# A change to a kernel

A Trainium2 kernel in raw Bass. Each change is traced through the code before it is run; then its result is given, and at the end why.

## The inputs

From the reference program:

~~~python
kernel_name = 'mk_hybrid_d1_jaxref_r8_27d63e'
~~~

The reference program's inputs, by name, type and shape:

~~~text
L0_attn_a_x: float32 [1, 2048, 128]
L0_attn_a_qkv_w: float32 [384, 128]
L0_attn_a_qkv_b: float32 [384]
L0_attn_a_proj_w: float32 [128, 128]
L0_attn_a_proj_b: float32 [128]
L0_attn_b_w_qkv: float32 [384, 128]
L0_attn_b_w_proj: float32 [128, 128]
L0_attn_b_b_proj: float32 [128]
L0_ffn_W_r: float32 [128, 128]
L0_ffn_W_k: float32 [128, 128]
L0_ffn_W_v: float32 [128, 128]
L0_ffn_mu_r: float32 [128]
L0_ffn_mu_k: float32 [128]
~~~

## The kernel

This version passes the check below. Parts that the changes do not touch are left out, as marked.

~~~python
from contextlib import ExitStack
import concourse.bass as bass
from concourse import mybir
ALU = mybir.AluOpType
ACT = mybir.ActivationFunctionType
AX = mybir.AxisListType
F32 = mybir.dt.float32
BF16 = mybir.dt.bfloat16
P = 128
N = 2048
C = 128
H = 16
D = C // H
NT = N // P
CHUNKS = 4
TPC = NT // CHUNKS
CW = N // CHUNKS
QUADS = 4
HQ = H // QUADS
UNITS = CHUNKS * QUADS
STEPS = NT
LN_EPS = 1e-5
Z_EPS = 2.0 ** -23
SCALE = float(D) ** -0.5
SL = 64
S_MAX = 32
S_C = 40
SCORE_BANKS = 3
PROBS = 8
LEAD = STEPS + 3
B_PAIR = 0
B_RING = 4
B_OUT = 7
W_COLS = {}
# ... lines 35 to 37 left out
W_TOTAL = sum(n for _, n in W_COLS.values())
W_FIRST = 6 * C
K_COS, K_SIN, K_IDENT, K_BLOCK, K_TOTAL = 0, 64, 128, 256, 384
def ring_places(first, last):
    places, at = {}, 0
    for n in range(first, last + 1):
        for kt in range(STEPS):
            if kt == 4 and n % QUADS == 0 and n > 0:
                for i in range(3):
                    places[("att", n, i)] = at
                    at += 1
            if kt == 8 and n + 2 < UNITS:
                places[("queries", n + 2)] = at
                at += 1
            for h in range(HQ):
                places[("scores", n, kt, h)] = at
                at += 1
            if kt == 15 and n + 1 < UNITS:
                places[("stack", n + 1)] = at
                at += 1
    return places, at
def build(nc, x_in, w_in, k_in, out):
    ctx = ExitStack()
    with ctx:
        def sb(name, shape, dt):
            return ctx.enter_context(nc.sbuf_tensor(name, shape, dt))
        def sem(name):
            return ctx.enter_context(nc.semaphore(name))
        ps = ctx.enter_context(nc.psum_tensor("ps", [P, 8, 512], F32))
        w = sb("w", [P, W_TOTAL], F32)
        kc = sb("kc", [P, K_TOTAL], F32)
        identb = sb("identb", [P, P], BF16)
# ... lines 70 to 77 left out
        kb = sb("kb", [P, H // 2, N], BF16)
        vt = sb("vt", [P, NT, H, 32], F32)
        qa = sb("qa", [P, 2, HQ, CW], BF16)
        qb = sb("qb", [P, 2, 2, CW], BF16)
        mpart = sb("mpart", [P, 2, TPC, HQ, TPC], F32)
# ... lines 83 to 90 left out
        qn_rows = qn_raw[:, :].bitcast(BF16).rearrange("p (t s) -> p t s", t=NT)
        qk, rot, tmp = first[:, 0], first[:, 1], first[:, 2]
        probs = kn_raw[:, 0:PROBS * 512].rearrange("p (b n) -> p b n", b=PROBS)
        at = PROBS * 512
        ot = kn_raw[:, at:at + 2 * 512].rearrange("p (b n) -> p b n", b=2)
        at += 2 * 512
        attn = kn_raw[:, at:at + CW].rearrange("p (t c) -> p t c", t=TPC)
        at += CW
        attT = kn_raw[:, at:at + 512]
        def wcol(name, a=0, b=None):
            at, n = W_COLS[name]
            return w[:, at + a:at + (n if b is None else b)]
        ident = kc[:, K_IDENT:K_IDENT + P]
# ... lines 104 to 141 left out
        pair_s = sem("pair_ready")
        pair_used = sem("pair_used")
        max_s = sem("max_ready")
        ring_s = sem("ring_ready")
        ring_used = sem("ring_used")
# ... lines 147 to 149 left out
        attn_s = sem("attn_ready")
        proj_s = sem("proj_ready")
        x1_s = sem("x1_ready")
# ... lines 153 to 168 left out
        head_items, head_n = ring_places(0, 0)
        body_items, body_n = ring_places(1, QUADS)
        tail_items, _ = ring_places(3 * QUADS + 1, UNITS - 1)
        RING0 = 3
        assert (RING0 + head_n) % SCORE_BANKS == 0 and body_n % SCORE_BANKS == 0
        class Part:
            def __init__(self, first, last, items, start, c=0, per_c=0):
                self.first, self.last, self.items, self.start, self.c, self.per = first, last, items, start, c, per_c
            def unit(self, n, times=1, plus=0):
                if self.per:
                    return self.c * (QUADS * times) + (n * times + plus)
                return n * times + plus
            def ring(self, key, plus=1):
                v = self.start + self.items[key] + plus
                return self.c * self.per + v if self.per else v
            def bank(self, key):
                return B_RING + (self.start + self.items[key]) % SCORE_BANKS
            def a_step(self, n, kt):
                s = n * STEPS + kt + LEAD
                if not self.per and s >= UNITS * STEPS:
                    return None
                return s // STEPS, s % STEPS
            def more(self, n, k):
                return bool(self.per) or n + k < UNITS
            def chunk_tile(self, n, t):
                if self.per:
                    return self.c * TPC + (TPC * (n // QUADS) + t)
                return TPC * (n // QUADS) + t
        def attention(eng, step):
            for n in range(0, 1):
                for kt in range(STEPS):
                    step(Part(0, 0, head_items, RING0), n, kt)
            with eng.Fori(0, CHUNKS - 1) as c:
                part = Part(1, QUADS, body_items, RING0 + head_n, c, body_n)
                for n in range(1, QUADS + 1):
                    for kt in range(STEPS):
                        step(part, n, kt)
            start = RING0 + head_n + (CHUNKS - 1) * body_n
            part = Part(3 * QUADS + 1, UNITS - 1, tail_items, start)
            for n in range(3 * QUADS + 1, UNITS):
                for kt in range(STEPS):
                    step(part, n, kt)
            return part
        def before():
            return Part(0, 0, {("queries", 0): 0, ("queries", 1): 1, ("stack", 0): 2}, 0)
        @block.sync
        def _(sp):
            xv = x_in.rearrange("(t p) c -> p t c", p=P)
            ov = out.rearrange("(t p) c -> p t c", p=P)
            sp.dma_start(x[:, 0:TPC, :], xv[:, 0:TPC, :]).then_inc(x_in_s[0], 16)
            sp.dma_start(kc[:, :], k_in).then_inc(k_s, 16)
            sp.dma_start(w[:, 0:W_FIRST], w_in[:, 0:W_FIRST]).then_inc(w1_s, 16)
            for i in range(1, CHUNKS):
                sp.dma_start(x[:, i * TPC:(i + 1) * TPC, :], xv[:, i * TPC:(i + 1) * TPC, :]).then_inc(x_in_s[i], 16)
            sp.dma_start(w[:, W_FIRST:], w_in[:, W_FIRST:]).then_inc(w2_s, 16)
            for i in range(CHUNKS):
                sp.wait_ge(xf_s, CHUNKS + i + 1)
                sp.dma_start(ov[:, i * TPC:(i + 1) * TPC, :], x[:, i * TPC:(i + 1) * TPC, :]).then_inc(out_s, 16)
            sp.wait_ge(out_s, 16 * CHUNKS)
        @block.gpsimd
        def _(pool):
            pool.memset(neghalf[:, :], -0.5).then_inc(half_s, 1)
            for raw in (qn_raw, kn_raw):
                words = raw[:, :].rearrange("p (g s) -> p g s", s=SL // 2)
                pool.memset(words[:, :, S_MAX // 2:S_C // 2], 0.0)
                last = pool.memset(words[:, :, (S_C + 16) // 2:], 0.0)
            last.then_inc(ve_s, 1)
            pool.wait_ge(ve_s, 1)
            pool.memset(kn_raw[:, :].bitcast(BF16).rearrange("p (g s) -> p g s", s=SL)[:, :, S_MAX:S_MAX + 2],
                        1.0).then_inc(pads_s, 1)
            def root(q, links):
                pool.wait_ge(stats_s, q + 1)
                if q >= 1:
                    pool.wait_ge(rstd_s, q)
                pool.tensor_scalar(ve[:, :], mv[:, q % 2, :, 1], LN_EPS, None, ALU.add).then_inc(ve_s, 1)
                pool.wait_ge(ve_s, links)
                pool.tensor_tensor(rstd[:, q % 2, :], ve[:, :], neghalf[:, :], ALU.pow).then_inc(rstd_s, 1)
            pool.wait_ge(half_s, 1)
            root(0, 2)
            pool.memset(vt[:, 0:TPC, :, D:], 0.0)
            pool.memset(qa[:, 0, :, :].bitcast(F32), 0.0)
            root(1, 3)
            pool.memset(vt[:, TPC:2 * TPC, :, D:], 0.0)
            pool.memset(qa[:, 1, :, :].bitcast(F32), 0.0)
            root(2, 4)
            pool.memset(vt[:, 2 * TPC:3 * TPC, :, D:], 0.0)
            root(3, 5)
            pool.memset(vt[:, 3 * TPC:, :, D:], 0.0).then_inc(ve_s, 1)
            pool.wait_ge(ve_s, 6)
            pool.memset(vt[:, :, :, D:D + 1], 1.0).then_inc(pads_s, 1)
            for q in range(CHUNKS, 4 * CHUNKS):
                root(q, q + 3)
        @block.scalar
        def _(act):
            def store_ht(q, dst):
                act.wait_ge(xt_s, q + 1)
                act.activation(dst, ps[:, B_OUT, :], ACT.Copy).then_inc(ht_s, 1)
            def repeats(i):
                act.wait_ge(split_s, i + 1)
                t = slice(i * TPC, (i + 1) * TPC)
                q, k = qn[:, t, :, :], kn[:, t, :, :]
                for z, to, of in ((q, 8, 0), (q, 24, 16), (q, S_C, 0), (k, 16, 0), (k, 24, 8), (k, S_C + 8, 0)):
                    last = act.activation(z[:, :, :, to:to + D], z[:, :, :, of:of + D], ACT.Copy)
                last.then_inc(dups_s, 1)
            def store_keys(i):
                for j in range(4):
                    item = 4 * i + j
                    act.wait_ge(kt_s, item + 1)
                    src = ps[:, B_RING + item % SCORE_BANKS, :].bitcast(BF16).rearrange("p (a n) -> p a n", a=2)
                    cols = slice(i * CW, (i + 1) * CW)
                    act.activation(kb[:, 2 * j:2 * j + 2, cols], src, ACT.Copy).then_inc(kt_used, 1)
            for i in range(CHUNKS):
                store_ht(i, ht0[:, 1 + i * CW:1 + (i + 1) * CW])
# ... lines 282 to 285 left out
            repeats(CHUNKS - 1)
            store_keys(CHUNKS - 2)
            store_keys(CHUNKS - 1)
            def store_queries(part, n):
                act.wait_ge(ring_s, part.ring(("queries", n)))
                src = ps[:, part.bank(("queries", n)), :].bitcast(BF16).rearrange("p (a n) -> p a n", a=2)
                for odd in range(2):
                    rows = slice(SL * odd, SL * odd + SL)
                    last = act.activation(qa[rows, n % 2, odd:HQ:2, :], src[rows, :, :], ACT.Copy)
                last.then_inc(ring_used, 1)
            def store_stack(part, n):
                act.wait_ge(ring_s, part.ring(("stack", n)))
                src = ps[:, part.bank(("stack", n)), :].bitcast(BF16).rearrange("p (a n) -> p a n", a=2)
                act.activation(qb[:, n % 2, :, :], src, ACT.Copy).then_inc(ring_used, 1)
            def store_sums(part, n):
                act.wait_ge(pv_s, part.unit(n, STEPS, STEPS))
                act.activation(ot[:, n % 2, :], ps[:, B_OUT, :], ACT.Copy).then_inc(ot_s, 1)
            def step(part, n, kt):
                if kt == 4 and ("att", n, 0) in part.items:
                    for i, cols in enumerate((slice(0, 256), slice(256, 384), slice(384, 512))):
                        act.wait_ge(ring_s, part.ring(("att", n, i)))
                        act.activation(attT[:, cols], ps[:, part.bank(("att", n, i)), 0:cols.stop - cols.start],
                                       ACT.Copy).then_inc(ring_used, 1)
                if kt == 8 and part.more(n, 2):
                    store_queries(part, n + 2)
                for h in range(HQ):
                    key = ("scores", n, kt, h)
                    act.wait_ge(ring_s, part.ring(key))
                    j = (n * STEPS + kt) * HQ + h
                    if h == 0 and n * STEPS + kt >= PROBS // HQ:
                        act.wait_ge(pv_s, part.unit(n, STEPS, kt - PROBS // HQ + 1))
                    act.activation(probs[:, j % PROBS, :], ps[:, part.bank(key), :], ACT.Exp,
                                   scale=SCALE).then_inc(ring_used, 1)
                if kt == 0 and n >= 1:
                    store_sums(part, n - 1)
                if kt == STEPS - 1 and part.more(n, 1):
                    store_stack(part, n + 1)
            start = before()
            act.wait_ge(pads_s, 2)
            store_queries(start, 0)
            store_queries(start, 1)
            store_stack(start, 0)
            end = attention(act, step)
            store_sums(end, UNITS - 1)
            act.wait_ge(on_s, UNITS + 1)
            act.activation(attT, ps[:, B_RING, :], ACT.Copy).then_inc(ot_s, 1)
            def ffn(s, i):
                q = CHUNKS * s + i
# ... lines 334 to 345 left out
            def ht_tail(stage, i):
                dst = ht1 if stage % 2 == 0 else ht0
                store_ht(CHUNKS * (stage + 1) + i, dst[:, 1 + i * CW:1 + (i + 1) * CW])
# ... lines 349 to 375 left out
        def _(pe):
            pe.wait_ge(k_s, 16)
            pe.wait_ge(identb_s, 1)
            def turn_xn(q):
                pe.wait_ge(xn_s, q + 1)
                if q >= 1:
                    pe.wait_ge(ht_s, q)
                for t in range(TPC):
                    last = pe.transpose(ps[:, B_OUT, t * P:(t + 1) * P], xn[:, q % 2, t, :], ident)
                last.then_inc(xt_s, 1)
            def turn_keys(i):
                pe.wait_ge(dups_s, i + 1)
                if i == 0:
                    pe.wait_ge(pads_s, 1)
                for j in range(4):
                    item = 4 * i + j
                    if item >= SCORE_BANKS:
                        pe.wait_ge(kt_used, item - SCORE_BANKS + 1)
                    dst = ps[:, B_RING + item % SCORE_BANKS, :].bitcast(BF16)
                    for a in range(2):
                        for t in range(TPC):
                            pr = 2 * j + a
                            src = kn_rows[:, i * TPC + t, 2 * SL * pr:2 * SL * (pr + 1)]
                            at = a * CW + t * P
                            last = pe.transpose(dst[:, at:at + P], src, identb[:, :])
                    last.then_inc(kt_s, 1)
            for i in range(CHUNKS):
# ... lines 403 to 406 left out
                for t in range(TPC):
                    tile = i * TPC + t
                    if tile >= 4:
                        pe.wait_ge(qkv_used, tile - 3)
                    pe.matmul(ps[:, t, 0:3 * C], ht0[:, 1 + tile * P:1 + (tile + 1) * P], wcol("qkv"),
                              start=True, stop=True).then_inc(qkv_s, 1)
                if i >= 2:
                    turn_keys(i - 2)
            turn_keys(CHUNKS - 2)
            turn_keys(CHUNKS - 1)
            def turn_q(n, bank, tiles):
                dst = ps[:, bank, :].bitcast(BF16)
                pe.sem_inc(turns_begun, 1)
                for a in range(2):
                    for t in range(TPC):
                        h = SL * (HQ * (n % QUADS) + 2 * a)
                        last = pe.transpose(dst[:, a * CW + t * P:a * CW + (t + 1) * P],
                                            tiles(t)[:, h:h + 2 * SL], identb[:, :])
                last.then_inc(ring_s, 1)
            def turn_queries(part, n):
                pe.wait_ge(ring_used, part.ring(("queries", n), 1 - SCORE_BANKS))
                turn_q(n, part.bank(("queries", n)), lambda t: q_tile(part.chunk_tile(n, t)))
            def turn_stack(part, n):
                pe.wait_ge(ring_used, part.ring(("stack", n), 1 - SCORE_BANKS))
                pe.wait_ge(max_s, part.unit(n, 1, 1))
                turn_q(n, part.bank(("stack", n)), lambda t: q_tile(part.chunk_tile(n, t)))
            def q_tile(tile):
                return qn_rows[:, bass.ds(tile, 1), :].rearrange("p a s -> p (a s)")
            def max_scores(part, n, s, begin=False):
                t, j = divmod(s, TPC)
                g = n % QUADS
                for pr in range(2):
                    if not (begin and n == 0 and s == 0):
                        pe.wait_ge(pair_used, part.unit(n, 2 * STEPS, 2 * s + pr - 1))
                    for a in range(2):
                        last = pe.matmul(ps[:, B_PAIR + 2 * pr + a, :], qa[:, n % 2, 2 * pr + a, t * P:(t + 1) * P],
                                         kb[:, 2 * g + pr, j * CW:(j + 1) * CW], start=True, stop=True)
                    last.then_inc(pair_s, 1)
            def sums(part, n, kt):
                g = n % QUADS
                if kt == 0 and n >= 1:
                    pe.wait_ge(ot_s, part.unit(n, 1, 0))
                pe.wait_ge(ring_used, part.ring(("scores", n, kt, HQ - 1)))
                for h in range(HQ):
                    j = (n * STEPS + kt) * HQ + h
                    last = pe.matmul(ps[32 * h:32 * h + 32, B_OUT, :], vt[:, kt, HQ * g + h, :],
                                     probs[:, j % PROBS, :], start=(kt == 0), stop=(kt == STEPS - 1))
                last.then_inc(pv_s, 1)
            def turn_sums(part, n, pairs):
                pe.wait_ge(ot_s, part.unit(n, 1, 1))
                pe.wait_ge(pair_used, pairs)
                for t in range(TPC):
                    last = pe.transpose(ps[:, B_PAIR, t * P:(t + 1) * P], ot[:, n % 2, t * P:(t + 1) * P], ident)
                last.then_inc(on_s, 1)
            def step(part, n, kt):
                a = part.a_step(n, kt)
                if a is not None:
                    if kt == 3 and n >= 1:
                        pe.wait_ge(attn_s, part.unit(n, 1, 0))
                    if kt == 7 and n >= 1 and n % QUADS == 0:
                        pe.wait_ge(x1_s, part.unit(n, 1, 0) // QUADS if part.per else n // QUADS)
                    if a[1] == 0:
                        pe.wait_ge(ring_used, part.ring(("queries", a[0])) if ("queries", a[0]) in part.items
                                   else RING0 - 1)
                    max_scores(part, *a)
                if kt == 4 and n >= 1 and n % QUADS == 0:
                    turn_attn(part, n)
                if kt == 8 and part.more(n, 2):
                    turn_queries(part, n + 2)
                for h in range(HQ):
                    key = ("scores", n, kt, h)
                    free = part.ring(key, 1 - SCORE_BANKS)
                    if kt == 0 and h == 0:
                        pe.wait_ge(ring_used, part.ring(key, 0))
                    else:
                        pe.wait_ge(ring_used, free)
                    rows = slice(SL * (h % 2), SL * (h % 2) + SL)
                    pe.matmul(ps[:, part.bank(key), :], kb[rows, 2 * (n % QUADS) + h // 2, kt * P:(kt + 1) * P],
                              qb[rows, n % 2, h // 2, :], start=True, stop=True).then_inc(ring_s, 1)
                if kt >= 1:
                    sums(part, n, kt - 1)
                elif n > part.first:
                    sums(part, n - 1, STEPS - 1)
                elif n >= 1:
                    carried_sums(part, n)
                if kt == 2 and n >= 1:
                    s = n * STEPS + kt + LEAD
                    pairs = part.unit(n, 2 * STEPS, 2 * (kt + LEAD) + 1) if part.a_step(n, kt) else 2 * UNITS * STEPS
                    turn_sums(part, n - 1, pairs)
                if kt == 6 and n >= 1 and n % QUADS == 0:
                    project(part, n)
                if kt == STEPS - 1 and part.more(n, 1):
                    turn_stack(part, n + 1)
            def carried_sums(part, n):
                g = (n - 1) % QUADS
                pe.wait_ge(ring_used, part.ring(("scores", n, 0, 0), -1))
                for h in range(HQ):
                    j = ((n - 1) * STEPS + STEPS - 1) * HQ + h
                    last = pe.matmul(ps[32 * h:32 * h + 32, B_OUT, :], vt[:, STEPS - 1, HQ * g + h, :],
                                     probs[:, j % PROBS, :], start=False, stop=True)
                last.then_inc(pv_s, 1)
            def turn_attn(part, n):
                pe.wait_ge(attn_s, part.unit(n, 1, 0))
                for i, tiles in enumerate(((0, 1), (2,), (3,))):
                    pe.wait_ge(ring_used, part.ring(("att", n, i), 1 - SCORE_BANKS))
                    for j, t in enumerate(tiles):
                        last = pe.transpose(ps[:, part.bank(("att", n, i)), j * P:(j + 1) * P], attn[:, t, :], ident)
                    last.then_inc(ring_s, 1)
            def project(part, n):
                pe.wait_ge(ring_used, part.ring(("att", n, 2)))
                pe.wait_ge(pair_used, part.unit(n, 2 * STEPS, 2 * (6 + LEAD) + 1))
                for t in range(TPC):
                    last = pe.matmul(ps[:, B_PAIR, t * P:(t + 1) * P], attT[:, t * P:(t + 1) * P], wcol("proj"),
                                     start=True, stop=True)
                last.then_inc(proj_s, 1)
            start = before()
            pe.wait_ge(kt_used, 4 * CHUNKS)
            for n in range(2):
                turn_q(n, start.bank(("queries", n)), q_tile)
            pe.wait_ge(qkv_used, NT)
            for s in range(LEAD):
                if s % STEPS == 0:
                    pe.wait_ge(ring_used, s // STEPS + 1)
                max_scores(start, s // STEPS, s % STEPS, begin=True)
            pe.wait_ge(max_s, 1)
            turn_q(0, start.bank(("stack", 0)), q_tile)
            pe.wait_ge(pads_s, 2)
            pe.wait_ge(w2_s, 16)
            end = attention(pe, step)
            sums(end, UNITS - 1, STEPS - 1)
            pe.wait_ge(attn_s, UNITS - 1)
            turn_sums(end, UNITS - 1, 2 * UNITS * STEPS)
            pe.wait_ge(attn_s, UNITS)
            for t in range(TPC):
                last = pe.transpose(ps[:, B_RING, t * P:(t + 1) * P], attn[:, t, :], ident)
            last.then_inc(on_s, 1)
            pe.wait_ge(ot_s, UNITS + 1)
            for t in range(TPC):
                last = pe.matmul(ps[:, B_PAIR, t * P:(t + 1) * P], attT[:, t * P:(t + 1) * P], wcol("proj"),
                                 start=True, stop=True)
            last.then_inc(proj_s, 1)
            def natural(bank, groups, width=P):
                for t in range(TPC):
                    for m, (z, at, wt) in enumerate(groups):
                        last = pe.matmul(ps[:, bank, t * width:(t + 1) * width], z[:, at + t * P:at + (t + 1) * P],
                                         wt, start=(m == 0), stop=(m == len(groups) - 1))
                return last
            def ffn_rk(s, ht, i):
                q = CHUNKS * s + i
                b = 3 * (i % 2)
                pe.wait_ge(ht_s, CHUNKS * (1 + 2 * s) + i + 1)
                if q >= 2:
                    pe.wait_ge(ks_s, q - 1)
                natural(b, ((ht, 1 + i * CW, wmix[:, 0, :]), (ht, i * CW, wmix[:, 1, :]))).then_inc(r_s, 1)
                pe.matmul(ps[:, b + 1, :], wmix[:, 2, :], ht[:, 1 + i * CW:1 + (i + 1) * CW], start=True, stop=False)
                pe.matmul(ps[:, b + 1, :], wmix[:, 3, :], ht[:, i * CW:(i + 1) * CW], start=False,
                          stop=True).then_inc(kk_s, 1)
            def ffn_v(s, i):
                q = CHUNKS * s + i
                pe.wait_ge(ks_s, q + 1)
                if q >= 2:
                    pe.wait_ge(xf_s, q - 1)
                natural(2 + 3 * (i % 2), ((ks[:, i % 2, :], 0, wcol("v")),)).then_inc(v_s, 1)
# ... lines 570 to 602 left out
            def lin_out(i):
                if i >= 1:
                    pe.wait_ge(ln_s, i)
                for t in range(TPC):
                    last = pe.matmul(ps[:, t // 2, (t % 2) * 256:(t % 2) * 256 + C + H],
                                     qt[:, i * CW + t * P:i * CW + (t + 1) * P], ctxm, start=True, stop=True)
                last.then_inc(lo_s, 1)
            def lin_turn(i):
                pe.wait_ge(ln_s, i + 1)
                if i >= 2:
                    pe.wait_ge(lta_s, i - 1)
                for t in range(TPC):
                    last = pe.transpose(ps[:, 4 + i % 2, t * P:(t + 1) * P], at3[:, i % 2, t, :], ident)
                last.then_inc(lt_s, 1)
            def lin_proj(i):
                pe.wait_ge(lta_s, i + 1)
                if i >= 1:
                    pe.wait_ge(lx_s, i)
                natural(6, ((att3[:, i % 2, :], 0, wcol("lin_proj")),)).then_inc(lp_s, 1)
# ... lines 622 to 637 left out
        def _(dve):
            links = [0]
            def link(ins):
                links[0] += 1
                ins.then_inc(chain, 1)
                dve.wait_ge(chain, links[0])
            dve.wait_ge(k_s, 16)
            dve.tensor_copy(identb[:, :], ident).then_inc(identb_s, 1)
            def ln_stats(q, i):
                if q >= 1:
                    dve.wait_ge(stats_s, q)
                if q >= 2:
                    dve.wait_ge(xn_s, q - 1)
                for t in range(TPC):
                    ins = dve.bn_stats(stats[:, t, :], x[:, i * TPC + t, :])
                link(ins)
                for t in range(TPC):
                    ins = dve.bn_aggr(mv[:, q % 2, t, :], stats[:, t, :])
                ins.then_inc(stats_s, 1)
            def ln_apply(q, i):
                dve.wait_ge(rstd_s, q + 1)
                dve.wait_ge(stats_s, q + 1)
                if q >= 2:
                    dve.wait_ge(xt_s, q - 1)
                for t in range(TPC):
                    ins = dve.tensor_scalar(xn[:, q % 2, t, :], x[:, i * TPC + t, :], mv[:, q % 2, t, 0:1],
                                            rstd[:, q % 2, t:t + 1], ALU.subtract, ALU.mult)
                ins.then_inc(xn_s, 1)
            def qkv_store(i):
                if i == 0:
                    dve.wait_ge(w1_s, 16)
                for t in range(TPC):
                    tile = i * TPC + t
                    dve.wait_ge(qkv_s, tile + 1)
                    dve.tensor_tensor(qk[:, t, :], ps[:, t, 0:2 * C], wcol("qkv_b", 0, 2 * C), ALU.add)
                    ins = dve.tensor_tensor(vt[:, tile, :, 0:D], ps[:, t, 2 * C:3 * C].rearrange("p (h d) -> p h d", h=H),
                                            wcol("qkv_b", 2 * C, 3 * C).rearrange("p (h d) -> p h d", h=H), ALU.add)
                    ins.then_inc(qkv_used, 1)
                dve.wait_ge(qkv_used, (i + 1) * TPC)
# ... lines 677 to 691 left out
            def split(i):
                t = slice(i * TPC, (i + 1) * TPC)
                r = rot.rearrange("p t (z h d) -> p t z h d", z=2, h=H)
                q, k, qs, ks_ = r[:, :, 0], r[:, :, 1], qn[:, t], kn[:, t]
                dve.tensor_copy(qs[:, :, :, 0:D], q)
                link(dve.tensor_copy(ks_[:, :, :, 0:D], k))
                dve.tensor_tensor(q, q, qs[:, :, :, 0:D], ALU.subtract)
                link(dve.tensor_tensor(k, k, ks_[:, :, :, 0:D], ALU.subtract))
                dve.tensor_copy(qs[:, :, :, 16:16 + D], q)
                link(dve.tensor_copy(ks_[:, :, :, 8:8 + D], k))
                dve.tensor_tensor(qs[:, :, :, S_C + 8:S_C + 8 + D], q, qs[:, :, :, 16:16 + D], ALU.subtract)
                dve.tensor_tensor(ks_[:, :, :, S_C:S_C + D], k, ks_[:, :, :, 8:8 + D], ALU.subtract).then_inc(split_s, 1)
            def take_x(i):
                dve.wait_ge(x_in_s[i], 16)
                ln_stats(i, i)
# ... lines 707 to 716 left out
            link(dve.tensor_tensor(x[:, :, :], x[:, :, :], pb, ALU.add))
            def take_max(part, n, s):
                t, j = divmod(s, TPC)
                for pr in range(2):
                    dve.wait_ge(pair_s, part.unit(n, 2 * STEPS, 2 * s + pr + 1))
                    dve.tensor_reduce(mpart[:, n % 2, t, 2 * pr:2 * pr + 2, j], ps[:, B_PAIR + 2 * pr:B_PAIR + 2 * pr + 2, :],
                                      AX.X, ALU.max).then_inc(pair_used, 1)
            LINKS_PER_UNIT = 3
            def put_max(part, n):
                g = n % QUADS
                before_ = part.unit(n, LINKS_PER_UNIT, links[0] - (1 if n else 0))
                dve.wait_ge(pair_used, part.unit(n, 2 * STEPS, 2 * STEPS))
                dve.tensor_reduce(negm[:, :, :], mpart[:, n % 2], AX.X, ALU.max, negate=True).then_inc(chain, 1)
                dve.wait_ge(chain, before_ + 1)
                tiles = bass.ds(part.chunk_tile(n, 0), TPC)
                slot = qn[:, tiles, HQ * g:HQ * g + HQ, S_MAX]
                dve.tensor_copy(slot, negm[:, :, :]).then_inc(chain, 1)
                dve.wait_ge(chain, before_ + 2)
                dve.tensor_tensor(qn[:, tiles, HQ * g:HQ * g + HQ, S_MAX + 1], negm[:, :, :], slot,
                                  ALU.subtract).then_inc(max_s, 1)
            def scale_sums(part, n):
                g = n % QUADS
                dve.wait_ge(on_s, part.unit(n, 1, 1))
                v = ps[:, B_PAIR, :].rearrange("p (t h s) -> p t h s", t=TPC, h=HQ)
                dve.reciprocal(rsum[:, :, :], v[:, :, :, D]).then_inc(chain, 1)
                ahead = min(n + 2, UNITS) if not part.per else None
                if ahead is not None:
                    dve.wait_ge(chain, links[0] + 2 * ahead + n + 1)
                else:
                    dve.wait_ge(chain, part.unit(n, LINKS_PER_UNIT, links[0] + 5))
                out_ = attn[:, :, 32 * g:32 * g + 32].rearrange(
                    "p t (h d) -> p t h d", h=HQ)
                dve.tensor_tensor(out_, v[:, :, :, 0:D], rsum[:, :, :].unsqueeze(3).broadcast_to([P, TPC, HQ, D]),
                                  ALU.mult).then_inc(attn_s, 1)
            def add_proj(part, n):
                dve.wait_ge(proj_s, part.unit(n, 1, 0) // QUADS if part.per else n // QUADS)
                tiles = x[:, bass.ds(part.chunk_tile(n, -TPC), TPC), :]
                dve.tensor_tensor(tiles, tiles, ps[:, B_PAIR, :].rearrange("p (t c) -> p t c", t=TPC),
                                  ALU.add).then_inc(x1_s, 1)
            def step(part, n, kt):
                a = part.a_step(n, kt)
                if a is not None:
                    take_max(part, *a)
                    if a[1] == STEPS - 1:
                        put_max(part, a[0])
                if kt == 2 and n >= 1:
                    scale_sums(part, n - 1)
                if kt == 6 and n >= 1 and n % QUADS == 0:
                    add_proj(part, n)
            start = before()
            for s in range(LEAD):
# ... lines 768 to 775 left out
            dve.tensor_tensor(tiles, tiles, ps[:, B_PAIR, :].rearrange("p (t c) -> p t c", t=TPC),
                              ALU.add).then_inc(x1_s, 1)
            dve.wait_ge(x1_s, CHUNKS)
            link(dve.tensor_scalar(onem, wcol("mu"), -1.0, 1.0, ALU.mult, ALU.add))
            for m, name in enumerate(("r", "k")):
# ... lines 781 to 785 left out
            def ffn_add(s, i):
                q = CHUNKS * s + i
                t = slice(i * TPC, (i + 1) * TPC)
                dve.wait_ge(sg_s, q + 1)
                dve.wait_ge(v_s, q + 1)
                link(dve.tensor_tensor(vs, ps[:, 2 + 3 * (i % 2), :], sg[:, i % 2, :], ALU.mult))
                dve.tensor_tensor(x[:, t, :], x[:, t, :], vs.rearrange("p (t c) -> p t c", t=TPC),
                                  ALU.add).then_inc(xf_s, 1)
                dve.wait_ge(xf_s, q + 1)
# ... lines 795 to 813 left out
            def lin_scale(i):
                dve.wait_ge(lo_s, i + 1)
                if i >= 2:
                    dve.wait_ge(lt_s, i - 1)
                v = ps[:, 0:2, :].rearrange("p b (t c) -> p (b t) c", t=2)
                link(dve.tensor_scalar(zz[:, 0], v[:, :, C:C + H], Z_EPS, None, ALU.add))
                link(dve.reciprocal(zz[:, 1], zz[:, 0]))
                dve.tensor_tensor(at3[:, i % 2].rearrange("p t (h d) -> p t h d", h=H),
                                  v[:, :, 0:C].rearrange("p t (h d) -> p t h d", h=H),
                                  zz[:, 1].unsqueeze(3).broadcast_to([P, TPC, H, D]), ALU.mult).then_inc(ln_s, 1)
            def lin_add(i):
                t = slice(i * TPC, (i + 1) * TPC)
                dve.wait_ge(lp_s, i + 1)
                dve.tensor_tensor(x[:, t, :], x[:, t, :], ps[:, 6, :].rearrange("p (t c) -> p t c", t=TPC),
                                  ALU.add).then_inc(lx_s, 1)
                dve.wait_ge(lx_s, i + 1)
                ln_stats(3 * CHUNKS + i, i)
# ... lines 831 to 838 left out
def rope_tables():
    import numpy as np
    inv = (np.float32(1.0) / np.float32(10000.0) ** (np.arange(0, D, 2, dtype=np.float32) / np.float32(D))).astype(np.float32)
    freqs = (np.arange(N, dtype=np.float32)[:, None] * inv[None, :]).astype(np.float32)
    def lay(z):
        return z.astype(np.float32).reshape(NT, P, D // 2).transpose(1, 0, 2).reshape(P, NT * D // 2)
    return lay(np.cos(freqs.astype(np.float64))), lay(np.sin(freqs.astype(np.float64)))
def kernel(**inputs):
# ... lines 847 to 850 left out
    def rows(v):
        return np.broadcast_to(v[None, :], (P, v.shape[0]))
# ... lines 853 to 866 left out
    args = [nc.dram_tensor(n, a.shape, mybir.dt.from_np(a.dtype), kind="ExternalInput").ap() for n, a in arrays.items()]
    out = nc.dram_tensor("out_dram", (N, C), F32, kind="ExternalOutput").ap()
# ... lines 869 to 872 left out
~~~

## The check

Each version is built for the chip and then run in the instruction-level simulator with its race detector on. The run must end, and the outputs must be finite and agree with the reference within bounds. A version can fail by a data race, a semaphore race, a deadlock, NaN or inf, wrong values, a read of memory that it has not written, or a refusal by the build. The simulator fills memory that was never written with NaN and refuses most reads of bytes that still belong to an earlier tile. The race detector takes semaphore waits and drains, with what follows from them, as order. Queue order serves between TensorE's matmuls and transposes, except in the row-tile case below; on another engine it does not order a compute instruction's write after an earlier compute instruction's read, whatever the distance. It also counts as data races, when nothing orders them, two engines on one PSUM bank and 32-partition quadrant, reads included; two matmuls from different row tiles of one tiling mode into one bank and quadrant; and two Pool instructions in which different Q7 cores both read or both write the same 16 partitions, the cores being counted from each operand's start partition. A wait on an engine's compute instruction covers its earlier compute instructions. Most reads of SBUF or PSUM bytes last written under another tensor's name are refused, padding included.

## Change 1, to the kernel above

~~~diff
--- before.py
+++ after.py
@@ -28,6 +28,11 @@
 SCORE_BANKS = 3
 PROBS = 8
 LEAD = STEPS + 3
+SUMS_STEP = 2
+ATT_STEP = 4
+PROJ_STEP = 6
+QUERY_STEPS = (8, 10)
+STACK_STEP = 14
 B_PAIR = 0
 B_RING = 4
 B_OUT = 7
@@ -42,20 +47,19 @@
     places, at = {}, 0
     for n in range(first, last + 1):
         for kt in range(STEPS):
-            if kt == 4 and n % QUADS == 0 and n > 0:
-                for i in range(3):
-                    places[("att", n, i)] = at
-                    at += 1
-            if kt == 8 and n + 2 < UNITS:
-                places[("queries", n + 2)] = at
-                at += 1
-            for h in range(HQ):
-                places[("scores", n, kt, h)] = at
-                at += 1
-            if kt == 15 and n + 1 < UNITS:
-                places[("stack", n + 1)] = at
+            before, after = [], []
+            if kt == ATT_STEP and n % QUADS == 0 and n > 0:
+                before = [("att", n, t) for t in range(TPC)]
+            if kt in QUERY_STEPS and n + 2 < UNITS:
+                before = [("queries", n + 2, QUERY_STEPS.index(kt))]
+            if kt == STACK_STEP and n + 1 < UNITS:
+                before, after = [("stack", n + 1, 0)], [("stack", n + 1, 1)]
+            for key in before + [("scores", n, kt, h) for h in range(HQ)] + after:
+                places[key] = at
                 at += 1
     return places, at
+def pair_order(s):
+    return (1, 0) if s in ((SUMS_STEP + 1 + LEAD) % STEPS, (PROJ_STEP + 1 + LEAD) % STEPS) else (0, 1)
 def build(nc, x_in, w_in, k_in, out):
     ctx = ExitStack()
     with ctx:
@@ -169,8 +173,8 @@
         head_items, head_n = ring_places(0, 0)
         body_items, body_n = ring_places(1, QUADS)
         tail_items, _ = ring_places(3 * QUADS + 1, UNITS - 1)
-        RING0 = 3
-        assert (RING0 + head_n) % SCORE_BANKS == 0 and body_n % SCORE_BANKS == 0
+        RING0 = 6
+        assert body_n % SCORE_BANKS == 0
         class Part:
             def __init__(self, first, last, items, start, c=0, per_c=0):
                 self.first, self.last, self.items, self.start, self.c, self.per = first, last, items, start, c, per_c
@@ -210,7 +214,8 @@
                     step(part, n, kt)
             return part
         def before():
-            return Part(0, 0, {("queries", 0): 0, ("queries", 1): 1, ("stack", 0): 2}, 0)
+            keys = [("queries", n, a) for n in range(2) for a in range(2)] + [("stack", 0, a) for a in range(2)]
+            return Part(0, 0, {key: i for i, key in enumerate(keys)}, 0)
         @block.sync
         def _(sp):
             xv = x_in.rearrange("(t p) c -> p t c", p=P)
@@ -286,28 +291,30 @@
             repeats(CHUNKS - 1)
             store_keys(CHUNKS - 2)
             store_keys(CHUNKS - 1)
-            def store_queries(part, n):
-                act.wait_ge(ring_s, part.ring(("queries", n)))
-                src = ps[:, part.bank(("queries", n)), :].bitcast(BF16).rearrange("p (a n) -> p a n", a=2)
+            def store_queries(part, n, a):
+                act.wait_ge(ring_s, part.ring(("queries", n, a)))
+                src = ps[:, part.bank(("queries", n, a)), 0:CW // 2].bitcast(BF16)
                 for odd in range(2):
                     rows = slice(SL * odd, SL * odd + SL)
-                    last = act.activation(qa[rows, n % 2, odd:HQ:2, :], src[rows, :, :], ACT.Copy)
+                    last = act.activation(qa[rows, n % 2, 2 * a + odd, :], src[rows, :], ACT.Copy)
                 last.then_inc(ring_used, 1)
-            def store_stack(part, n):
-                act.wait_ge(ring_s, part.ring(("stack", n)))
-                src = ps[:, part.bank(("stack", n)), :].bitcast(BF16).rearrange("p (a n) -> p a n", a=2)
-                act.activation(qb[:, n % 2, :, :], src, ACT.Copy).then_inc(ring_used, 1)
+            def store_stack(part, n, a):
+                act.wait_ge(ring_s, part.ring(("stack", n, a)))
+                src = ps[:, part.bank(("stack", n, a)), 0:CW // 2].bitcast(BF16)
+                act.activation(qb[:, n % 2, a, :], src, ACT.Copy).then_inc(ring_used, 1)
             def store_sums(part, n):
                 act.wait_ge(pv_s, part.unit(n, STEPS, STEPS))
                 act.activation(ot[:, n % 2, :], ps[:, B_OUT, :], ACT.Copy).then_inc(ot_s, 1)
             def step(part, n, kt):
-                if kt == 4 and ("att", n, 0) in part.items:
-                    for i, cols in enumerate((slice(0, 256), slice(256, 384), slice(384, 512))):
-                        act.wait_ge(ring_s, part.ring(("att", n, i)))
-                        act.activation(attT[:, cols], ps[:, part.bank(("att", n, i)), 0:cols.stop - cols.start],
+                if ("att", n, 0) in part.items and kt == ATT_STEP:
+                    for t in range(TPC):
+                        act.wait_ge(ring_s, part.ring(("att", n, t)))
+                        act.activation(attT[:, t * P:(t + 1) * P], ps[:, part.bank(("att", n, t)), 0:P],
                                        ACT.Copy).then_inc(ring_used, 1)
-                if kt == 8 and part.more(n, 2):
-                    store_queries(part, n + 2)
+                if kt in QUERY_STEPS and part.more(n, 2):
+                    store_queries(part, n + 2, QUERY_STEPS.index(kt))
+                if kt == STACK_STEP and part.more(n, 1):
+                    store_stack(part, n + 1, 0)
                 for h in range(HQ):
                     key = ("scores", n, kt, h)
                     act.wait_ge(ring_s, part.ring(key))
@@ -318,13 +325,15 @@
                                    scale=SCALE).then_inc(ring_used, 1)
                 if kt == 0 and n >= 1:
                     store_sums(part, n - 1)
-                if kt == STEPS - 1 and part.more(n, 1):
-                    store_stack(part, n + 1)
+                if kt == STACK_STEP and part.more(n, 1):
+                    store_stack(part, n + 1, 1)
             start = before()
             act.wait_ge(pads_s, 2)
-            store_queries(start, 0)
-            store_queries(start, 1)
-            store_stack(start, 0)
+            for n in range(2):
+                for a in range(2):
+                    store_queries(start, n, a)
+            for a in range(2):
+                store_stack(start, 0, a)
             end = attention(act, step)
             store_sums(end, UNITS - 1)
             act.wait_ge(on_s, UNITS + 1)
@@ -414,34 +423,27 @@
                     turn_keys(i - 2)
             turn_keys(CHUNKS - 2)
             turn_keys(CHUNKS - 1)
-            def turn_q(n, bank, tiles):
-                dst = ps[:, bank, :].bitcast(BF16)
+            def turn_q(part, key):
+                _, n, a = key
+                free = part.ring(key, 1 - SCORE_BANKS)
+                if not isinstance(free, int) or free > 0:
+                    pe.wait_ge(ring_used, free)
                 pe.sem_inc(turns_begun, 1)
+                dst = ps[:, part.bank(key), :].bitcast(BF16)
+                h = SL * (HQ * (n % QUADS) + 2 * a)
+                for t in range(TPC):
+                    rows = qn_rows[:, bass.ds(part.chunk_tile(n, t), 1), :].rearrange("p a s -> p (a s)")
+                    last = pe.transpose(dst[:, t * P:(t + 1) * P], rows[:, h:h + 2 * SL], identb[:, :])
+                last.then_inc(ring_s, 1)
+            def max_scores(part, n, s, at):
+                t, j = divmod(s, TPC)
+                pr = pair_order(s)[at]
+                if not (isinstance(part.unit(n), int) and n == 0 and s == 0):
+                    pe.wait_ge(pair_used, part.unit(n, 2 * STEPS, 2 * s - 1 + pair_order((s - 1) % STEPS).index(pr)))
                 for a in range(2):
-                    for t in range(TPC):
-                        h = SL * (HQ * (n % QUADS) + 2 * a)
-                        last = pe.transpose(dst[:, a * CW + t * P:a * CW + (t + 1) * P],
-                                            tiles(t)[:, h:h + 2 * SL], identb[:, :])
-                last.then_inc(ring_s, 1)
-            def turn_queries(part, n):
-                pe.wait_ge(ring_used, part.ring(("queries", n), 1 - SCORE_BANKS))
-                turn_q(n, part.bank(("queries", n)), lambda t: q_tile(part.chunk_tile(n, t)))
-            def turn_stack(part, n):
-                pe.wait_ge(ring_used, part.ring(("stack", n), 1 - SCORE_BANKS))
-                pe.wait_ge(max_s, part.unit(n, 1, 1))
-                turn_q(n, part.bank(("stack", n)), lambda t: q_tile(part.chunk_tile(n, t)))
-            def q_tile(tile):
-                return qn_rows[:, bass.ds(tile, 1), :].rearrange("p a s -> p (a s)")
-            def max_scores(part, n, s, begin=False):
-                t, j = divmod(s, TPC)
-                g = n % QUADS
-                for pr in range(2):
-                    if not (begin and n == 0 and s == 0):
-                        pe.wait_ge(pair_used, part.unit(n, 2 * STEPS, 2 * s + pr - 1))
-                    for a in range(2):
-                        last = pe.matmul(ps[:, B_PAIR + 2 * pr + a, :], qa[:, n % 2, 2 * pr + a, t * P:(t + 1) * P],
-                                         kb[:, 2 * g + pr, j * CW:(j + 1) * CW], start=True, stop=True)
-                    last.then_inc(pair_s, 1)
+                    last = pe.matmul(ps[:, B_PAIR + 2 * pr + a, :], qa[:, n % 2, 2 * pr + a, t * P:(t + 1) * P],
+                                     kb[:, 2 * (n % QUADS) + pr, j * CW:(j + 1) * CW], start=True, stop=True)
+                last.then_inc(pair_s, 1)
             def sums(part, n, kt):
                 g = n % QUADS
                 if kt == 0 and n >= 1:
@@ -460,46 +462,55 @@
                 last.then_inc(on_s, 1)
             def step(part, n, kt):
                 a = part.a_step(n, kt)
-                if a is not None:
-                    if kt == 3 and n >= 1:
-                        pe.wait_ge(attn_s, part.unit(n, 1, 0))
-                    if kt == 7 and n >= 1 and n % QUADS == 0:
-                        pe.wait_ge(x1_s, part.unit(n, 1, 0) // QUADS if part.per else n // QUADS)
-                    if a[1] == 0:
-                        pe.wait_ge(ring_used, part.ring(("queries", a[0])) if ("queries", a[0]) in part.items
-                                   else RING0 - 1)
-                    max_scores(part, *a)
-                if kt == 4 and n >= 1 and n % QUADS == 0:
+                def maximum(at):
+                    if a is None:
+                        return
+                    if pair_order(a[1])[at] == 0:
+                        if kt == SUMS_STEP + 1 and n >= 1:
+                            pe.wait_ge(attn_s, part.unit(n, 1, 0))
+                        if kt == PROJ_STEP + 1 and n >= 1 and n % QUADS == 0:
+                            pe.wait_ge(x1_s, part.unit(n, 1, 0) // QUADS)
+                    if a[1] == 0 and at == 0:
+                        key = ("queries", a[0], 1)
+                        pe.wait_ge(ring_used, part.ring(key) if key in part.items else 4)
+                    max_scores(part, *a, at)
+                def scores(heads):
+                    for h in heads:
+                        key = ("scores", n, kt, h)
+                        pe.wait_ge(ring_used, part.ring(key, 1 - SCORE_BANKS))
+                        rows = slice(SL * (h % 2), SL * (h % 2) + SL)
+                        pe.matmul(ps[:, part.bank(key), :], kb[rows, 2 * (n % QUADS) + h // 2, kt * P:(kt + 1) * P],
+                                  qb[rows, n % 2, h // 2, :], start=True, stop=True).then_inc(ring_s, 1)
+                swapped = a is not None and pair_order(a[1]) == (1, 0)
+                maximum(0)
+                if kt == ATT_STEP and n >= 1 and n % QUADS == 0:
                     turn_attn(part, n)
-                if kt == 8 and part.more(n, 2):
-                    turn_queries(part, n + 2)
-                for h in range(HQ):
-                    key = ("scores", n, kt, h)
-                    free = part.ring(key, 1 - SCORE_BANKS)
-                    if kt == 0 and h == 0:
-                        pe.wait_ge(ring_used, part.ring(key, 0))
-                    else:
-                        pe.wait_ge(ring_used, free)
-                    rows = slice(SL * (h % 2), SL * (h % 2) + SL)
-                    pe.matmul(ps[:, part.bank(key), :], kb[rows, 2 * (n % QUADS) + h // 2, kt * P:(kt + 1) * P],
-                              qb[rows, n % 2, h // 2, :], start=True, stop=True).then_inc(ring_s, 1)
+                if kt in QUERY_STEPS and part.more(n, 2):
+                    turn_q(part, ("queries", n + 2, QUERY_STEPS.index(kt)))
+                if kt == STACK_STEP and part.more(n, 1):
+                    pe.wait_ge(max_s, part.unit(n, 1, 2))
+                    turn_q(part, ("stack", n + 1, 0))
+                scores((0, 1))
+                if not swapped:
+                    maximum(1)
+                scores((2, 3))
                 if kt >= 1:
                     sums(part, n, kt - 1)
                 elif n > part.first:
                     sums(part, n - 1, STEPS - 1)
                 elif n >= 1:
                     carried_sums(part, n)
-                if kt == 2 and n >= 1:
-                    s = n * STEPS + kt + LEAD
-                    pairs = part.unit(n, 2 * STEPS, 2 * (kt + LEAD) + 1) if part.a_step(n, kt) else 2 * UNITS * STEPS
-                    turn_sums(part, n - 1, pairs)
-                if kt == 6 and n >= 1 and n % QUADS == 0:
+                if swapped:
+                    maximum(1)
+                if kt == SUMS_STEP and n >= 1:
+                    turn_sums(part, n - 1, part.unit(n, 2 * STEPS, 2 * (kt + LEAD) + 1) if a else 2 * UNITS * STEPS)
+                if kt == PROJ_STEP and n >= 1 and n % QUADS == 0:
                     project(part, n)
-                if kt == STEPS - 1 and part.more(n, 1):
-                    turn_stack(part, n + 1)
+                if kt == STACK_STEP and part.more(n, 1):
+                    turn_q(part, ("stack", n + 1, 1))
             def carried_sums(part, n):
                 g = (n - 1) % QUADS
-                pe.wait_ge(ring_used, part.ring(("scores", n, 0, 0), -1))
+                pe.wait_ge(ring_used, part.ring(("scores", n, 0, 0), 0))
                 for h in range(HQ):
                     j = ((n - 1) * STEPS + STEPS - 1) * HQ + h
                     last = pe.matmul(ps[32 * h:32 * h + 32, B_OUT, :], vt[:, STEPS - 1, HQ * g + h, :],
@@ -507,14 +518,12 @@
                 last.then_inc(pv_s, 1)
             def turn_attn(part, n):
                 pe.wait_ge(attn_s, part.unit(n, 1, 0))
-                for i, tiles in enumerate(((0, 1), (2,), (3,))):
-                    pe.wait_ge(ring_used, part.ring(("att", n, i), 1 - SCORE_BANKS))
-                    for j, t in enumerate(tiles):
-                        last = pe.transpose(ps[:, part.bank(("att", n, i)), j * P:(j + 1) * P], attn[:, t, :], ident)
-                    last.then_inc(ring_s, 1)
+                for t in range(TPC):
+                    pe.wait_ge(ring_used, part.ring(("att", n, t), 1 - SCORE_BANKS))
+                    pe.transpose(ps[:, part.bank(("att", n, t)), 0:P], attn[:, t, :], ident).then_inc(ring_s, 1)
             def project(part, n):
-                pe.wait_ge(ring_used, part.ring(("att", n, 2)))
-                pe.wait_ge(pair_used, part.unit(n, 2 * STEPS, 2 * (6 + LEAD) + 1))
+                pe.wait_ge(ring_used, part.ring(("att", n, TPC - 1)))
+                pe.wait_ge(pair_used, part.unit(n, 2 * STEPS, 2 * (PROJ_STEP + LEAD) + 1))
                 for t in range(TPC):
                     last = pe.matmul(ps[:, B_PAIR, t * P:(t + 1) * P], attT[:, t * P:(t + 1) * P], wcol("proj"),
                                      start=True, stop=True)
@@ -522,14 +531,17 @@
             start = before()
             pe.wait_ge(kt_used, 4 * CHUNKS)
             for n in range(2):
-                turn_q(n, start.bank(("queries", n)), q_tile)
+                for a in range(2):
+                    turn_q(start, ("queries", n, a))
             pe.wait_ge(qkv_used, NT)
             for s in range(LEAD):
                 if s % STEPS == 0:
-                    pe.wait_ge(ring_used, s // STEPS + 1)
-                max_scores(start, s // STEPS, s % STEPS, begin=True)
+                    pe.wait_ge(ring_used, 2 * (s // STEPS) + 2)
+                for at in range(2):
+                    max_scores(start, s // STEPS, s % STEPS, at)
             pe.wait_ge(max_s, 1)
-            turn_q(0, start.bank(("stack", 0)), q_tile)
+            for a in range(2):
+                turn_q(start, ("stack", 0, a))
             pe.wait_ge(pads_s, 2)
             pe.wait_ge(w2_s, 16)
             end = attention(pe, step)
@@ -717,9 +729,10 @@
             link(dve.tensor_tensor(x[:, :, :], x[:, :, :], pb, ALU.add))
             def take_max(part, n, s):
                 t, j = divmod(s, TPC)
-                for pr in range(2):
-                    dve.wait_ge(pair_s, part.unit(n, 2 * STEPS, 2 * s + pr + 1))
-                    dve.tensor_reduce(mpart[:, n % 2, t, 2 * pr:2 * pr + 2, j], ps[:, B_PAIR + 2 * pr:B_PAIR + 2 * pr + 2, :],
+                for at, pr in enumerate(pair_order(s)):
+                    dve.wait_ge(pair_s, part.unit(n, 2 * STEPS, 2 * s + at + 1))
+                    dve.tensor_reduce(mpart[:, n % 2, t, 2 * pr:2 * pr + 2, j],
+                                      ps[:, B_PAIR + 2 * pr:B_PAIR + 2 * pr + 2, :],
                                       AX.X, ALU.max).then_inc(pair_used, 1)
             LINKS_PER_UNIT = 3
             def put_max(part, n):
@@ -759,9 +772,9 @@
                     take_max(part, *a)
                     if a[1] == STEPS - 1:
                         put_max(part, a[0])
-                if kt == 2 and n >= 1:
+                if kt == SUMS_STEP and n >= 1:
                     scale_sums(part, n - 1)
-                if kt == 6 and n >= 1 and n % QUADS == 0:
+                if kt == PROJ_STEP and n >= 1 and n % QUADS == 0:
                     add_proj(part, n)
             start = before()
             for s in range(LEAD):
~~~

### Trace

1. Hunks, in order.
- Constants SUMS_STEP 2, ATT_STEP 4, PROJ_STEP 6, QUERY_STEPS (8, 10), STACK_STEP 14.
- `ring_places`: att takes 4 items, queries 2, stack 2 (one before and one after the scores of kt 14). New `pair_order`.
- RING0 goes from 3 to 6 and an assert is narrowed; `before()` holds 6 keys.
- ACT: `store_queries`/`store_stack` work by half `a`, att by four tiles, the prologue by halves (qa, qb, attT, ring_s, ring_used).
- PE: `turn_q` merged; `max_scores` takes one pair at a time; `step` rearranged; the special wait at kt 0, h 0 goes; `carried_sums` waits with plus 0; `turn_attn` and `project` follow the new keys.
- PE prologue: four query turns, two stack turns, query waits of 2 and 4.
- DVE: `take_max` follows `pair_order`; named steps.

2. Ring counts. The head has 64 + 2 + 2 = 68 items, so the body starts at 6 + 68 = 74. The body has 4·68 + 4 = 276 items, and 276 % 3 = 0, so each trip has the same banks. `bank` uses `(self.start + self.items[key]) % SCORE_BANKS` with start 74, which needs no divisibility of its own. The dropped half of the assert is harmless.

3. Does ACT consume items in PE's order? PE at kt 14: stack 0, scores 0 to 3, sums, stack 1. ACT: `store_stack(part, n + 1, 0)`, four exps, `store_stack(part, n + 1, 1)`. `ring_places` lists the same. At kt 4 and at kt 8/10 both engines put the extra items before the scores. The orders agree.

4. Pair order. (2+1+19) % 16 = 6 and (6+1+19) % 16 = 10, so s = 6 and s = 10 are swapped, met at kt 3 and kt 7. A pair last taken at step s−1 in position idx brings the count to 2(s−1)+idx+1 = 2s−1+idx, which is what `2 * s - 1 + pair_order((s - 1) % STEPS).index(pr)` gives. At s = 7, pr 0: 13 + 1 = 14, the second reduce of s 6. At s = 0 of unit 1: 32 − 1 + 0 = 31. Correct. DVE enumerates the same order.

5. Is bank 0 safe at kt 3 with the attn wait delayed? At kt 3 `maximum(0)` takes pr 1, banks 2 and 3, while `turn_sums` wrote bank 0. The pr 0 matmuls come after sums, behind `pe.wait_ge(attn_s, part.unit(n, 1, 0))`. DVE runs `scale_sums` at kt 2 before its kt 3 waits, so there is no cycle. At kt 7 the x1_s wait does the same for `project`. At kt 2 and 6 the order is (0, 1), so the count 2·(kt+19)+1 is indeed pr 0's reduce.

6. Queries. For unit n+2, max step s = 0 falls at kt 13, after kt 8 and 10; `key = ("queries", a[0], 1)` waits for the second half, which implies the first, as ACT increments in order. Overwriting qa[n%2] at kt 8: unit n's max matmuls lie before the turn on PE, and ACT waits on that turn's ring_s, so the wait covers them. In the prologue, 2 covers queries 0 and 4 covers queries 1.

7. `carried_sums`: the item before ("scores", n, 0, 0) is now ("scores", n−1, 15, 3), since stack moved to kt 14. Plus 0 counts through it, which is the last exp. Correct.

8. Stack turn at kt 14: `max_s, part.unit(n, 1, 2)` is n+2, unit n+1's put_max, issued at kt 12. The same number as the old unit(n+1, 1, 1). Good.

9. The removed wait. The old code had `if kt == 0 and h == 0: pe.wait_ge(ring_used, part.ring(key, 0))`, which made the stack's store into qb precede the first score matmul. Now each score waits only `part.ring(key, 1 - SCORE_BANKS)`, key position + 1 − 3. Is qb still covered?
- Middle unit: stack half 1 sits at position p, four scores of kt 15 follow, and the next unit's h 0 is at p+5. Its wait is p+3, and half 1's store brings ring_used to p+1. Covered.
- First unit: `before()` gives queries 0 to 3, stack halves 4 and 5. ("scores", 0, 0, 0) is at RING0 + 0 = 6 and waits 6 − 2 = 4. The store of stack half 0 brings ring_used to 5, half 1 to 6. There is no kt 15 in between.

10. The first trip in detail: h 0 waits 4 and reads `qb[rows, n % 2, h // 2, :]` = qb[0:64, 0, 0], written by ACT's `store_stack(start, 0, 0)`, complete only at 5. A value of 4 means only that the four query halves are stored. h 1 waits 5 (half 0, fine); h 2 waits 6 (half 1, fine). Only h 0 is short, by one.

11. Does another PE wait close it? Before that matmul PE passes: max_s ≥ 1 (before the stack turns), the turns' own ring_used waits 2 and 3, pads_s, w2_s, and in `maximum(0)` for unit 1, s 3, pair_used ≥ 32 + 5 = 37. pair_used is raised by DVE on max matmuls that PE issued in the LEAD loop, before the stack turns; DVE's printed path there waits on pair_s and chain, not on ACT's qb store. pads_s comes from Pool and w2_s from a DMA. None carries ACT's fifth increment. Bank 0 of the ring (item 6 % 3) is free at count 4, so the wait serves the bank only.

12. ACT's write and PE's read are on different engines, and the Trainium skill's big-picture page says engines run in parallel and are ordered only through semaphores. Nothing orders this pair. The pair_used wait may delay PE by up to one reduce, so the store may land first in time, but that is not order.

13. Remaining places: `turn_q` for the prologue with free ≤ 0 skips its wait for items 0 to 2, closed by kt_used 16. `turn_attn` waits item−2 per tile, and `project` waits for the fourth tile. `turns_begun` now rises twice as often; no waiter on it is printed, so that stays open. Half-bank bf16 transposes are full pairs, with legal dtypes.

14. Weighing: steps 9 to 11 show one unordered write/read on qb, certain on every schedule for a detector that goes by semaphores. Reading unwritten qb is possible only if timing is unfavourable. Forecast: a data race on qb between ACT's store of stack half 0 and the first score matmul.

Verdict before the run: it fails with a data race (chance of passing: 5 in 100).

### Result

The version failed with a data race.

~~~text
RaceCondition: Single-core race (core 0)
WRITE(qb) without proper synchronization with prior op READ(qb) which is PE instruction #263, but this WRITE is only synchronized with PE instructions through #256.
Prior Instruction I-2666 :  PE Matmult wait:S[ring_used]>=4 out=[dt.float32@ps_set+2048:[[4096, 128], [1, 512]]] in=[dt.bfloat16@qb_set:[[2048, 64], [1, 512]], dt.bfloat16@kb_set:[[16384, 64], [1, 128]]] start_tensor_calc=True stop_tensor_calc=True tile_size=(64, 128) tile_position=(0, 0)  update:S[ring_ready]++1
Current Instruction I-249 : ACT Activation wait:S[ring_ready]>=5 out=[dt.bfloat16@qb_set:[[2048, 128], [1, 512]]] in=[dt.bfloat16@ps_set+5120:[[8192, 128], [1, 512]], 0, 1, 0] func=ActivationFunctionType.Copy  update:S[ring_used]++1
~~~

## Trying a fix

Steps 10 to 12 found this: matmul I-2666, PE #263, reads `qb` at `ring_used` 4, while activation I-249, released by `ring_ready` 5, writes half 0 and raises `ring_used` to 5. PE must wait for both stack stores, count `RING0`, before `attention`.

~~~diff
--- before.py
+++ after.py
@@ -543,4 +543,5 @@
             for a in range(2):
                 turn_q(start, ("stack", 0, a))
+            pe.wait_ge(ring_used, RING0)
             pe.wait_ge(pads_s, 2)
             pe.wait_ge(w2_s, 16)
~~~

ACT makes six prologue stores, so `ring_used` 6 puts both `qb` halves before the first score matmul. Their releasing turns are already issued, so the wait cannot block itself. Later units have four score items between the stack's second half and head 0, which covers them. The remaining risk is a second fault hidden behind this one, perhaps at a left-out use of `turns_begun`; the printed counts for pairs, ring banks and stores agree. Chance of passing: 86 in 100.

The patched version passed the check.

The patched version passed; it was not run on a chip. The patch cures the fault. The try's sentence that PE must wait for both stack stores, "count `RING0`, before `attention`", is too strong: head 0 needs `ring_used` 5, and head 2 already waits for 6. `RING0` therefore gives up the overlap of half 1's store with heads 0 and 1 and the first `maximum(0)`. A wait for 5 before the first h 0 matmul would do. The hunks were not tested one by one.

## Why change 1 failed

The rule is that only a semaphore orders two engines; the Trainium skill states it in its big-picture page. Before the change, `if kt == 0 and h == 0: pe.wait_ge(ring_used, part.ring(key, 0))` gave 3 + 0 = 3, the count that `store_stack(start, 0)` produced, so it protected `qb`. A chip could be harmed too: without that order the matmul can read `qb` before the store and give wrong scores (not run).

The trace in hindsight. Steps 9 and 10 decided it, and they hold on a recount: h 0 "waits 6 − 2 = 4", while h 1 waits 5 and h 2 waits 6, so only h 0 falls short. Step 11's numbers hold too (37 for `pair_used`, 2 and 3 for the stack turns). Part of that step rested on left-out lines, since the body of the DVE's loop over LEAD is not printed; the message bears it out. Step 13 left `turns_begun` open because no waiter is printed; the patched version passes with those increments unchanged.

To carry over. When a change moves producers into different ring items and drops a special wait, recompute the first trip separately: a wait that frees a ring bank need not cover the operand stored from an earlier ring item.
